# A change to a kernel

A Trainium2 kernel in Tile. Each change is traced through the code before it is run; then its result is given, and at the end why.

## The inputs

From the reference program:

~~~python
kernel_name = 'mk_sandwich_d2_jaxref_r8_bb7b89'
~~~

The reference program's inputs, by name, type and shape:

~~~text
L0_attn_hidden_states: float32 [4, 512, 256]
L0_attn_in_proj_w: float32 [4640, 256]
L0_attn_z_bias: float32 [256]
L0_attn_conv_w: float32 [4352, 4]
L0_attn_conv_b: float32 [4352]
L0_attn_D: float32 [32]
L0_attn_out_proj_w: float32 [256, 256]
L0_attn_norm1_w: float32 [256]
L0_attn_norm2_w: float32 [256]
L0_attn_gate_w: float32 [1024, 256]
L0_attn_up_w: float32 [1024, 256]
L0_attn_down_w: float32 [256, 1024]
L0_ffn_w_router: float32 [256, 8]
L0_ffn_w_fc: float32 [8, 256, 256]
L0_ffn_w_proj: float32 [8, 256, 256]
L1_attn_in_proj_w: float32 [512, 256]
L1_attn_gate_proj_w: float32 [512, 256]
L1_attn_out_proj_w: float32 [256, 512]
L1_attn_conv_weight: float32 [512, 4]
L1_attn_conv_bias: float32 [512]
L1_attn_dt_w: float32 [8, 64]
L1_attn_dt_b: float32 [8]
L1_attn_A_log: float32 [8, 64]
L1_attn_B: float32 [8, 64]
L1_attn_C: float32 [8, 64]
L1_attn_D: float32 [8, 64]
L1_ffn_gate: float32 [8, 256]
L1_ffn_expert_bias: float32 [8]
L1_ffn_w1: float32 [8, 128, 256]
L1_ffn_w2: float32 [8, 256, 128]
L1_ffn_w3: float32 [8, 128, 256]
L1_ffn_shared_w1: float32 [128, 256]
L1_ffn_shared_w2: float32 [256, 128]
L1_ffn_shared_w3: float32 [128, 256]
~~~

## The kernel

This version passes the check below. Lines that stand in the diff are not repeated here, as marked.

~~~python
from contextlib import ExitStack
import concourse.bass as bass
import concourse.tile as tile
from concourse import mybir
from concourse.masks import make_identity
from concourse._compat import with_exitstack
F32 = mybir.dt.float32
BF16 = mybir.dt.bfloat16
AF = mybir.ActivationFunctionType
ALU = mybir.AluOpType
AX = mybir.AxisListType
PSUM = bass.MemoryType.PSUM
B, L, DM = 4, 512, 256
P = 128
NC = L // P
NH = 32
NG = 8
EPS = 1e-5
NEG = -1e30
COLS = [
    ("norm1", 2), ("norm2", 2), ("zb", 2), ("cw", 34 * 4), ("cb", 34), ("D0", 2),
    ("cw1", 16), ("cb1", 4), ("alog", 4), ("B1", 4), ("C1", 4), ("D1", 4),
]
OFF, _o = {}, 0
for _n, _w in COLS:
    OFF[_n] = _o
    _o += _w
NCOL = _o
@with_exitstack
def tile_layers(
    ctx: ExitStack,
    tc: tile.TileContext,
    x_in: bass.AP,
    cols: bass.AP,
    w_in: bass.AP,
    w_out: bass.AP,
    w_gate: bass.AP,
    w_up: bass.AP,
    w_down: bass.AP,
    w_router: bass.AP,
    w_fc: bass.AP,
    w_proj: bass.AP,
    w1_in: bass.AP,
    w1_gate: bass.AP,
    w1_out: bass.AP,
    dt_w: bass.AP,
    dt_b: bass.AP,
    f_gate: bass.AP,
    f_bias: bass.AP,
    f_w1: bass.AP,
    f_w3: bass.AP,
    f_w2: bass.AP,
    s_w1: bass.AP,
    s_w3: bass.AP,
    s_w2: bass.AP,
    out: bass.AP,
):
# ... lines 58 to 67 stand in the diff
        xs.append(xt)
    nc.sync.dma_start(out=xs[0], in_=x_in[0].rearrange("(c p) d -> p c d", p=P))
    col = base.tile([P, NCOL], F32, tag="col", name="col")
    nc.sync.dma_start(out=col, in_=cols)
    def cv(name, i=0):
# ... lines 73 to 89 stand in the diff
        for c in range(NC):
            V.bn_stats(st[:, c, :], src[:, c, :])
            V.bn_aggr(mv[:, c, :], st[:, c, :])
        return mv
    def rsqrt(src, tag):
        ve = small.tile([P, NC], F32, tag=tag + "e", name=tag + "e")
        V.tensor_scalar_add(ve, src, EPS)
        r = small.tile([P, NC], F32, tag=tag, name=tag)
        G.tensor_tensor(r, ve, nhalf, ALU.pow)
        return r
    def norm_to(dst, src, mv, r, c):
        V.tensor_scalar(dst, src, mv[:, c, 0:1], r[:, c : c + 1], ALU.subtract, ALU.mult)
    def transposed(dst, tiles, scale=None):
        for k in range(2):
            p = ps("pj")
            for c in range(NC):
                T.transpose(p[:, c * P : (c + 1) * P], tiles[c][:, k * P : (k + 1) * P], ident)
            if scale is None:
                S.copy(dst[:, k, :], p)
            else:
                S.activation(dst[:, k, :], p, AF.Copy, scale=scale(k))
    def layernorm_T(pool, b):
        mv = stats(xs[b])
        r = rsqrt(mv[:, :, 1], "rs")
        xn = pool.tile([P, NC, DM], F32, tag="n4", name="xn", bufs=3)
        for c in range(NC):
            norm_to(xn[:, c, :], xs[b][:, c, :], mv, r, c)
        xT = pool.tile([P, 2, L], F32, tag="xT", name="xT", bufs=2)
        transposed(xT, [xn[:, c, :] for c in range(NC)])
        return xT
    def add_layernorm(pool, b, r_sb):
        mv = stats(r_sb)
        r = rsqrt(mv[:, :, 1], "rs")
        for c in range(NC):
            o = pool.tile([P, DM], F32, tag="lno", name="lno", bufs=2)
            norm_to(o, r_sb[:, c, :], mv, r, c)
            V.tensor_tensor(xs[b][:, c, :], xs[b][:, c, :], o, ALU.add)
    def conv(dst, p, w, bias):
        S.activation(dst, p, AF.Identity, bias=bias, scale=w(3))
        for s in (1, 2, 3):
            V.scalar_tensor_tensor(dst[:, s:], p[:, : L - s], w(3 - s), dst[:, s:], ALU.mult, ALU.add)
    def log1p_exp(pool, z_ps, shape, tag, bias=None):
        e = pool.tile(shape, F32, tag=tag + "e", name=tag + "e", bufs=1)
        if bias is None:
            S.activation(e, z_ps, AF.Abs)
        else:
            S.activation(e, z_ps, AF.Abs, bias=bias)
        S.activation(e, e, AF.Exp, scale=-1.0)
        u = pool.tile(shape, F32, tag=tag + "u", name=tag + "u", bufs=1)
        V.tensor_scalar_add(u, e, 1.0)
        d = pool.tile(shape, F32, tag=tag + "d", name=tag + "d", bufs=1)
        V.scalar_tensor_tensor(d, u, -1.0, e, ALU.add, ALU.subtract)
        S.activation(u, u, AF.Ln)
        V.tensor_tensor(u, u, d, ALU.subtract)
        return u
    def top1(l, pool, tag):
        shape = [P, NC, 8]
        m = pool.tile([P, NC], F32, tag=tag + "m", name=tag + "m")
        V.tensor_reduce(m, l, AX.X, ALU.max)
        r = pool.tile(shape, F32, tag=tag + "r", name=tag + "r")
        V.tensor_tensor(r, l, m.unsqueeze(2).to_broadcast(shape), ALU.is_equal)
        V.tensor_tensor(r, r, rev.unsqueeze(1).to_broadcast(shape), ALU.mult)
        q = pool.tile([P, NC], F32, tag=tag + "q", name=tag + "q")
        V.tensor_reduce(q, r, AX.X, ALU.max)
        V.tensor_tensor(r, r, q.unsqueeze(2).to_broadcast(shape), ALU.is_equal)
        return m, r
    def top2(l, pool):
        m1, o1 = top1(l, pool, "ta")
        l2 = pool.tile([P, NC, 8], F32, tag="tl", name="tl")
        V.scalar_tensor_tensor(l2, o1, -3e38, l, ALU.mult, ALU.add)
        m2, o2 = top1(l2, pool, "tb")
        return m1, o1, m2, o2
    def router(xT, w):
        p = ps("pj")
        lg = p[:, : NC * 8].rearrange("p (c e) -> p c e", e=8)
        for c in range(NC):
            for k in range(2):
                T.matmul(lg[:, c, :], xT[:, k, c * P : (c + 1) * P], w[:, k, :], start=(k == 0), stop=(k == 1))
        return lg
    def weights_T(wt, pool):
        p = ps("pj")
        for c in range(NC):
            T.transpose(p[:8, c * P : (c + 1) * P], wt[:, c, :], ident)
        wT = pool.tile([8, L], F32, tag="wT", name="wT", bufs=2)
        S.copy(wT, p[:8, :])
        return wT
    def rows(pt):
        return pt.rearrange("p (c d) -> p c d", d=DM)
    h1s = [base.tile([P, NC, DM], F32, tag=f"h{b}", name=f"h{b}") for b in range(B)]
    ffw = base.tile([P, 2, 1024], F32, tag="ffg", name="ffg")
    ffu = base.tile([P, 2, 1024], F32, tag="ffu", name="ffu")
    ffd = base.tile([P, 8, DM], F32, tag="ffd", name="ffd")
# ... lines 182 to 187 stand in the diff
        load_win(0, 512)
        load_win(4608, 4640)
        for b in range(1, B):
            nc.scalar.dma_start(out=xs[b], in_=x_in[b].rearrange("(c p) d -> p c d", p=P))
        for g in range(NG):
            load_win(512 + g * 256, 768 + g * 256)
            load_win(2560 + g * 256, 2816 + g * 256)
        wo = w0.tile([P, 2, DM], F32, tag="wo", name="wo")
        nc.sync.dma_start(out=wo, in_=w_out)
        nc.sync.dma_start(out=ffw, in_=w_gate)
        nc.sync.dma_start(out=ffu, in_=w_up)
        nc.sync.dma_start(out=ffd, in_=w_down)
        tri_u = w0.tile([P, P], F32, tag="tri_u", name="tri_u")
        G.memset(tri_u, 1.0)
        G.affine_select(out=tri_u, in_=tri_u, compare_op=ALU.is_ge, fill=0.0, base=0,
                        pattern=[[1, P]], channel_multiplier=-1)
        tri_s = w0.tile([P, P], F32, tag="tri_s", name="tri_s")
        G.memset(tri_s, 1.0)
        G.affine_select(out=tri_s, in_=tri_s, compare_op=ALU.is_gt, fill=0.0, base=0,
# ... lines 207 to 233 stand in the diff
            mv = stats(x)
            r = rsqrt(mv[:, :, 1], "rs")
            q = small.tile([P, NC], F32, tag="q", name="q")
            V.tensor_tensor(q, mv[:, :, 1], r, ALU.mult)
            V.tensor_tensor(q, q, r, ALU.mult)
            r2 = rsqrt(q, "rq")
            V.tensor_tensor(r2, r2, r, ALU.mult)
            us = []
            for c in range(NC):
                norm_to(h0[:, c, :], x[:, c, :], mv, r, c)
                u = wk.tile([P, DM], F32, tag="u", name="u", bufs=4)
                norm_to(u, x[:, c, :], mv, r2, c)
                us.append(u)
            uT = wk.tile([P, 2, L], F32, tag="uT", name="uT", bufs=2)
            transposed(uT, us, lambda k: cv("norm1", k))
            def proj(col0, n=P):
                p = ps("pj")
                for k in range(2):
                    T.matmul(p[:n, :], win[:, k, col0 : col0 + n], uT[:, k, :], start=(k == 0), stop=(k == 1))
                return p
            p = ps("pj")
            dt = p[:, : NC * NH].rearrange("p (c h) -> p c h", h=NH)
            for c in range(NC):
                for k in range(2):
# ... lines 258 to 295 stand in the diff
                conv(BT, proj(512 + pr * P), lambda t: cv("cw", m * 4 + t), cv("cb", m))
# ... lines 297 to 377 stand in the diff
                    c = c2 * 2 + i
                    for k in range(2):
                        T.matmul(p[:, i * DM : (i + 1) * DM], gT[:, k, c * P : (c + 1) * P], wo[:, k, :],
                                 start=(k == 0), stop=(k == 1))
                V.tensor_tensor(h0[:, c2 * 2 : c2 * 2 + 2, :], h0[:, c2 * 2 : c2 * 2 + 2, :], rows(p), ALU.add)
    def store(b):
# ... lines 384 to 393 stand in the diff
    w1i = weight(w1_in, "w1i")
    w1g = weight(w1_gate, "w1g")
    w1o = weight(w1_out, "w1o")
    dtw = weight(dt_w, "dtw")
    dtb = weight(dt_b, "dtb")
    fg = weight(f_gate, "fg")
    fb = weight(f_bias, "fb")
    fw1 = weight(f_w1, "fw1", BF16)
    fw3 = weight(f_w3, "fw3", BF16)
    fw2 = weight(f_w2, "fw2", BF16)
    sw1 = weight(s_w1, "sw1")
    sw3 = weight(s_w3, "sw3")
    sw2 = weight(s_w2, "sw2")
    for b in range(B):
        h1 = h1s[b]
        mv = stats(h1)
        q = small.tile([P, NC], F32, tag="q", name="q")
        V.tensor_tensor(q, mv[:, :, 0], mv[:, :, 0], ALU.mult)
        V.tensor_tensor(q, q, mv[:, :, 1], ALU.add)
        r = rsqrt(q, "rs")
        v = wk.tile([P, NC, DM], F32, tag="n4", name="v", bufs=3)
        for c in range(NC):
            V.tensor_scalar_mul(v[:, c, :], h1[:, c, :], r[:, c : c + 1])
        vT = wk.tile([P, 2, L], F32, tag="xT", name="vT", bufs=2)
        transposed(vT, [v[:, c, :] for c in range(NC)], lambda k: cv("norm2", k))
        hT = [wk.tile([P, 4, L], F32, tag="q8", name=f"hT{i}", bufs=3) for i in range(2)]
        for f in range(8):
            gp, up = ps("cb"), ps("df")
            for p, w in ((gp, ffw), (up, ffu)):
                for k in range(2):
                    T.matmul(p, w[:, k, f * P : (f + 1) * P], vT[:, k, :], start=(k == 0), stop=(k == 1))
            sg = wk.tile([P, L], F32, tag="s2", name="sg", bufs=3)
            S.activation(sg, gp, AF.Silu)
            V.tensor_tensor(hT[f // 4][:, f % 4, :], sg, up, ALU.mult)
        for c2 in range(2):
            p = ps("pj")
            for i in range(2):
                c = c2 * 2 + i
                for f in range(8):
                    T.matmul(p[:, i * DM : (i + 1) * DM], hT[f // 4][:, f % 4, c * P : (c + 1) * P], ffd[:, f, :],
                             start=(f == 0), stop=(f == 7))
            V.tensor_tensor(h1[:, c2 * 2 : c2 * 2 + 2, :], h1[:, c2 * 2 : c2 * 2 + 2, :], rows(p), ALU.add)
        add_layernorm(wk, b, h1)
    def route0(b):
        xT = layernorm_T(wk, b)
        lg = small.tile([P, NC, 8], F32, tag="lg", name="lg")
        V.tensor_copy(lg, router(xT, wr))
        m1, o1, m2, o2 = top2(lg, small)
        V.tensor_tensor(m2, m2, m1, ALU.subtract)
        e = small.tile([P, NC], F32, tag="e", name="e")
        S.activation(e, m2, AF.Exp)
        p1 = small.tile([P, NC], F32, tag="p1", name="p1")
        V.tensor_scalar_add(p1, e, 1.0)
        V.reciprocal(p1, p1)
        V.tensor_tensor(e, e, p1, ALU.mult)
        shape = [P, NC, 8]
        V.tensor_tensor(o1, o1, p1.unsqueeze(2).to_broadcast(shape), ALU.mult)
        V.tensor_tensor(o2, o2, e.unsqueeze(2).to_broadcast(shape), ALU.mult)
        V.tensor_tensor(o1, o1, o2, ALU.add)
        return xT, weights_T(o1, wk)
    nxt = route0(0)
    for b in range(B):
        xT, wT = nxt
        if b + 1 < B:
            nxt = route0(b + 1)
        acc = [ps("cb"), ps("cb"), ps("df"), ps("df")]
        pend = []
        def flush(n):
            while len(pend) > n:
                i, h = pend.pop(0)
                for c in range(NC):
                    T.matmul(acc[c][:, :DM], h[:, c * P : (c + 1) * P], pj[:, i // 2, i % 2, :],
                             start=(i == 0), stop=(i == 15))
        for e in range(8):
            wb = ps("y")
            T.matmul(wb, sel8[:, e, :], wT, start=True, stop=True)
            wbs = wk.tile([P, L], F32, tag="a2", name="wbs", bufs=2)
            S.copy(wbs, wb)
            for d in range(2):
                p = ps("pj")
                for k in range(2):
                    T.matmul(p, fc[:, e, k, d * P : (d + 1) * P], xT[:, k, :], start=(k == 0), stop=(k == 1))
                rl = wk.tile([P, L], F32, tag="s2", name="rl", bufs=3)
                S.activation(rl, p, AF.Relu)
                h = wk.tile([P, L], F32, tag="h", name="h", bufs=4)
                V.tensor_tensor(h, rl, wbs, ALU.mult)
                V.tensor_tensor(h, h, rl, ALU.mult)
                pend.append((e * 2 + d, h))
                flush(1)
        flush(0)
        rsb = wk.tile([P, NC, DM], F32, tag="n4", name="rsb", bufs=3)
        for c in range(NC):
            S.copy(rsb[:, c, :], acc[c][:, :DM])
        add_layernorm(wk, b, rsb)
    sel2 = w2.tile([8, 4, 2, 64], F32, tag="sel2", name="sel2")
    G.memset(sel2, 1.0)
    G.affine_select(out=sel2, in_=sel2, compare_op=ALU.is_equal, fill=0.0, base=0,
                    pattern=[[-2, 4], [-1, 2], [0, 64]], channel_multiplier=1)
    An = w2.tile([P, 4], F32, tag="An", name="An")
    S.activation(An, col[:, OFF["alog"] : OFF["alog"] + 4], AF.Exp)
    V.tensor_scalar_mul(An, An, -1.0)
    for b in range(B):
        xT = layernorm_T(wk, b)
        X = wk.tile([P, 4, L], F32, tag="q8", name="X", bufs=3)
        Gt = wk.tile([P, 4, L], F32, tag="q8", name="Gt", bufs=3)
        for m in range(4):
            p = ps("pj")
            for k in range(2):
                T.matmul(p, w1i[:, k, m * P : (m + 1) * P], xT[:, k, :], start=(k == 0), stop=(k == 1))
            cx = wk.tile([P, L], F32, tag="s2", name="cx", bufs=3)
            conv(cx, p, lambda t, m=m: cv("cw1", m * 4 + t), cv("cb1", m))
            S.activation(X[:, m, :], cx, AF.Silu)
        dp = ps("y")
        for m in range(4):
            T.matmul(dp[:8, :], dtw[:, m, :], X[:, m, :], start=(m == 0), stop=(m == 3))
        dts = wk.tile([8, L], F32, tag="dts", name="dts", bufs=1)
        l1p = log1p_exp(wk, dp[:8, :], [8, L], "sq", bias=dtb)
        V.tensor_scalar(dts, dp[:8, :], dtb, 0.0, ALU.add, ALU.max)
        V.tensor_tensor(dts, dts, l1p, ALU.add)
        for m in range(4):
            p = ps("pj")
            for k in range(2):
                T.matmul(p, w1g[:, k, m * P : (m + 1) * P], xT[:, k, :], start=(k == 0), stop=(k == 1))
            S.activation(Gt[:, m, :], p, AF.Sigmoid)
        cm = wk.tile([P, 4, L], F32, tag="q8", name="cm", bufs=3)
        for m in range(4):
            db = ps("cb")
            T.matmul(db, sel2[:, m, :, :].rearrange("p a c -> p (a c)"), dts, start=True, stop=True)
            a = wk.tile([P, L], F32, tag="a2", name="a", bufs=2)
            S.activation(a, db, AF.Exp, scale=An[:, m : m + 1])
            u = wk.tile([P, L], F32, tag="h", name="uu", bufs=4)
            V.scalar_tensor_tensor(u, db, cv("B1", m), X[:, m, :], ALU.mult, ALU.mult)
            s = wk.tile([P, L], F32, tag="h", name="ss", bufs=4)
            V.tensor_tensor_scan(s, a, u, 0.0, ALU.mult, ALU.add)
            t = wk.tile([P, L], F32, tag="h", name="t", bufs=4)
            S.activation(t, X[:, m, :], AF.Copy, scale=cv("D1", m))
            V.scalar_tensor_tensor(t, s, cv("C1", m), t, ALU.mult, ALU.add)
            G.tensor_tensor(cm[:, m, :], t, Gt[:, m, :], ALU.mult)
        rsb = wk.tile([P, NC, DM], F32, tag="n4", name="rsb", bufs=3)
        for c2 in range(2):
            p = ps("df")
            for i in range(2):
                c = c2 * 2 + i
                for m in range(4):
                    T.matmul(p[:, i * DM : (i + 1) * DM], cm[:, m, c * P : (c + 1) * P], w1o[:, m, :],
                             start=(m == 0), stop=(m == 3))
            S.copy(rsb[:, c2 * 2 : c2 * 2 + 2, :], rows(p))
        add_layernorm(wk, b, rsb)
    def route1(b):
        xT = layernorm_T(wk, b)
        sc = small.tile([P, NC, 8], F32, tag="lg", name="sg")
        S.activation(sc, router(xT, fg), AF.Sigmoid)
        sel = small.tile([P, NC, 8], F32, tag="sel", name="sel")
        V.tensor_tensor(sel, sc, fb.unsqueeze(1).to_broadcast([P, NC, 8]), ALU.add)
        _, o1, _, o2 = top2(sel, small)
        V.tensor_tensor(o1, o1, o2, ALU.add)
        V.tensor_tensor(o1, o1, sc, ALU.mult)
        return xT, weights_T(o1, wk)
    nxt = route1(0)
    for b in range(B):
        xT, wT = nxt
        if b + 1 < B:
            nxt = route1(b + 1)
        def gated(dst, w1, w3, rhs):
            gp, up = ps("cb"), ps("df")
            for p, w in ((gp, w1), (up, w3)):
                for k in range(2):
                    T.matmul(p, w[:, k, :], rhs[:, k, :], start=(k == 0), stop=(k == 1))
            sg = wk.tile([P, L], F32, tag="s2", name="sg", bufs=3)
            S.activation(sg, gp, AF.Silu)
            V.tensor_tensor(dst, sg, up, ALU.mult)
        hs = wk.tile([P, L], F32, tag="hs", name="hs")
        gated(hs, sw1, sw3, xT)
        he = wk.tile([P, 8, L], BF16, tag="q8", name="he", bufs=3)
        for e in range(8):
            wb = ps("y")
            T.matmul(wb, sel8[:, e, :], wT, start=True, stop=True)
            xb = wk.tile([P, 2, L], BF16, tag="xb", name="xb", bufs=2)
            V.tensor_tensor(xb, xT, wb.unsqueeze(1).to_broadcast([P, 2, L]), ALU.mult)
            gated(he[:, e, :], fw1[:, e, :, :], fw3[:, e, :, :], xb)
        rsb = wk.tile([P, NC, DM], F32, tag="n4", name="rsb", bufs=3)
        for c2 in range(2):
            p = ps("pj")
            for i in range(2):
                c = c2 * 2 + i
                o = p[:, i * DM : (i + 1) * DM]
                T.matmul(o, hs[:, c * P : (c + 1) * P], sw2, start=True, stop=False)
                for e in range(8):
                    T.matmul(o, he[:, e, c * P : (c + 1) * P], fw2[:, e, :], start=False, stop=(e == 7))
            S.copy(rsb[:, c2 * 2 : c2 * 2 + 2, :], rows(p))
        add_layernorm(wk, b, rsb)
        store(b)
def _arranged(i):
    import numpy as np
    def f(n):
        return np.asarray(i[n])
    def kt(w, k):
        return np.ascontiguousarray(w.reshape(k, P, -1).transpose(1, 0, 2))
# ... lines 592 to 604 stand in the diff
            cols(f(z + "A_log").reshape(-1)),
            cols(f(z + "B").reshape(-1)),
            cols(f(z + "C").reshape(-1)),
            cols(f(z + "D").reshape(-1)),
        ],
        axis=1,
    )
    dtw = f(z + "dt_w")
    placed = np.zeros((P, 4, 8), dtw.dtype)
    for h in range(8):
        r = (h % 2) * 64
        placed[r : r + 64, h // 2, h] = dtw[h]
    g = "L1_ffn_"
    per_expert = lambda w: np.ascontiguousarray(w.reshape(8, 2, P, -1).transpose(2, 0, 1, 3))
# ... lines 619 to 625 stand in the diff
        "w_down": kt(f(a + "down_w").T, 8),
        "w_router": kt(f("L0_ffn_w_router"), 2),
        "w_fc": per_expert(f("L0_ffn_w_fc")),
        "w_proj": per_expert(f("L0_ffn_w_proj")),
        "w1_in": kt(f(z + "in_proj_w").T, 2),
        "w1_gate": kt(f(z + "gate_proj_w").T, 2),
        "w1_out": kt(f(z + "out_proj_w").T, 4),
        "dt_w": placed,
        "dt_b": np.ascontiguousarray(f(z + "dt_b").reshape(8, 1)),
        "f_gate": kt(f(g + "gate").T, 2),
        "f_bias": np.ascontiguousarray(np.broadcast_to(f(g + "expert_bias"), (P, 8))),
        "f_w1": per_expert(f(g + "w1").transpose(0, 2, 1)),
        "f_w3": per_expert(f(g + "w3").transpose(0, 2, 1)),
        "f_w2": np.ascontiguousarray(f(g + "w2").transpose(2, 0, 1)),
        "s_w1": kt(f(g + "shared_w1").T, 2),
        "s_w3": kt(f(g + "shared_w3").T, 2),
        "s_w2": np.ascontiguousarray(f(g + "shared_w2").T),
    }
def kernel(**inputs):
    import numpy as _np
    import concourse.bacc as _bacc
    import concourse.tile as _tile
    from concourse import mybir as _mybir
    from concourse.bass_utils import run_bass_kernel_spmd as _run
    nc = _bacc.Bacc("TRN2", target_bir_lowering=False, num_devices=1)
    arrays, args = {}, []
    for name, a in _arranged(inputs).items():
        a = _np.ascontiguousarray(a)
        arrays[f"in_{name}_dram"] = a
        args.append(nc.dram_tensor(f"in_{name}_dram", a.shape, _mybir.dt.from_np(a.dtype), kind="ExternalInput").ap())
    o = nc.dram_tensor("out_0_dram", (B, L, DM), _mybir.dt.float32, kind="ExternalOutput").ap()
    with _tile.TileContext(nc) as tc:
        tile_layers(tc, *args, o)
    r = _run(nc, [arrays], core_ids=[0])
    return r.results[0]["out_0_dram"]
~~~

## The check

Each version is built for the chip and then run in the instruction-level simulator with its race detector on. The run must end, and the outputs must be finite and agree with the reference within bounds. A version can fail by a data race, a semaphore race, a deadlock, NaN or inf, wrong values, a read of memory that it has not written, or a refusal by the build. The simulator fills memory that was never written with NaN and refuses most reads of bytes that still belong to an earlier tile. Tile gives a tile its slot at its first write; tiles of one tag take their slots in the order in which the code first writes them, while other ready work may be reordered; a deadlock over slots is found when the kernel is built.

## Change 1, to the kernel above

~~~diff
--- before.py
+++ after.py
@@ -58,10 +58,12 @@
     nc = tc.nc
     V, S, G, T = nc.vector, nc.scalar, nc.gpsimd, nc.tensor
     base = ctx.enter_context(tc.tile_pool(name="base", bufs=1))
-    psum = ctx.enter_context(tc.tile_pool(name="psum", bufs=1, space=PSUM))
     small = ctx.enter_context(tc.tile_pool(name="small", bufs=2))
-    def ps(tag):
-        return psum.tile([P, 512], F32, tag=tag, name=f"ps_{tag}", bufs={"pj": 3, "cb": 2, "df": 2, "y": 1}[tag])
+    banks = [None]
+    held = {"pj": 3, "cb": 2, "df": 2, "y": 1}
+    def ps(tag, n=1):
+        bufs = 1 if n > 1 or tag in ("yA", "yB") else min(held[tag], 2 if banks[0].name == "psum0" else 9)
+        return banks[0].tile([P, n * 512], F32, tag=tag, name=f"ps_{tag}", bufs=bufs)
     xs = []
     for b in range(B):
         xt = base.tile([P, NC, DM], F32, tag=f"x{b}", name=f"x{b}")
@@ -73,17 +75,11 @@
         return col[:, OFF[name] + i : OFF[name] + i + 1]
     ident = base.tile([P, P], F32, tag="ident", name="ident")
     make_identity(nc, ident)
-    identb = base.tile([P, P], BF16, tag="identb", name="identb")
-    V.tensor_copy(identb, ident)
     nhalf = base.tile([P, NC], F32, tag="nhalf", name="nhalf")
     G.memset(nhalf, -0.5)
     rev = base.tile([P, 8], F32, tag="rev", name="rev")
     for i in range(8):
         G.memset(rev[:, i : i + 1], float(8 - i))
-    sel8 = base.tile([8, 8, P], F32, tag="sel8", name="sel8")
-    G.memset(sel8, 1.0)
-    G.affine_select(out=sel8, in_=sel8, compare_op=ALU.is_equal, fill=0.0, base=0,
-                    pattern=[[-1, 8], [0, P]], channel_multiplier=1)
     def stats(src):
         st = small.tile([P, NC, 6], F32, tag="st", name="st")
         mv = small.tile([P, NC, 2], F32, tag="mv", name="mv")
@@ -182,6 +178,7 @@
     with ExitStack() as c1:
         w0 = c1.enter_context(tc.tile_pool(name="w0", bufs=1))
         wk = c1.enter_context(tc.tile_pool(name="wk0", bufs=1))
+        banks[0] = c1.enter_context(tc.tile_pool(name="psum0", bufs=1, space=PSUM))
         win = w0.tile([P, 2, 4640], F32, tag="win", name="win")
         def load_win(a, z):
             nc.sync.dma_start(out=win[:, :, a:z], in_=w_in[:, :, a:z])
@@ -207,27 +204,42 @@
                         pattern=[[-1, P]], channel_multiplier=1)
         ones = w0.tile([P, P], F32, tag="ones", name="ones")
         G.memset(ones, 1.0)
-        maskb = w0.tile([P, 4, P], BF16, tag="maskb", name="maskb")
+        maskb = w0.tile([P, P], BF16, tag="maskb", name="maskb")
         G.memset(maskb, 0.0)
         G.affine_select(out=maskb, in_=maskb, compare_op=ALU.is_ge, fill=NEG, base=0,
-                        pattern=[[0, 4], [1, P]], channel_multiplier=-1)
-        bd = w0.tile([P, 2], F32, tag="bd", name="bd")
-        G.memset(bd, 0.0)
-        G.memset(bd[0:64, 0:1], 1.0)
-        G.memset(bd[64:128, 1:2], 1.0)
-        Ld = w0.tile([P, NC, P], F32, tag="Ld", name="Ld")
-        G.memset(Ld, 1.0)
-        G.affine_select(out=Ld, in_=Ld, compare_op=ALU.is_equal, fill=0.0, base=-32,
-                        pattern=[[-1, NC], [0, P]], channel_multiplier=1)
-        Rd = w0.tile([P, NH, P], F32, tag="Rd", name="Rd")
-        G.memset(Rd, -1.0)
-        G.affine_select(out=Rd, in_=Rd, compare_op=ALU.is_equal, fill=0.0, base=0,
-                        pattern=[[-1, NH], [0, P]], channel_multiplier=1)
-        ctz = []
-        for i in range(4):
-            z = w0.tile([P, 2, L], F32, tag=f"ctz{i}", name=f"ctz{i}")
+                        pattern=[[1, P]], channel_multiplier=-1)
+        identb = w0.tile([P, P], BF16, tag="identb", name="identb")
+        V.tensor_copy(identb, ident)
+        bdm = w0.tile([P, 4, 8], F32, tag="bdm", name="bdm")
+        G.memset(bdm, 0.0)
+        for q in range(4):
+            e = q % 2
+            G.memset(bdm[e * 64 : (e + 1) * 64, q, :], 1.0)
+        St = w0.tile([P, 16, P], F32, tag="St", name="St")
+        G.memset(St, 1.0)
+        G.affine_select(out=St[0:64], in_=St[0:64], compare_op=ALU.is_equal, fill=0.0, base=0,
+                        pattern=[[-1, 16], [0, P]], channel_multiplier=1)
+        G.affine_select(out=St[64:128], in_=St[64:128], compare_op=ALU.is_equal, fill=0.0, base=-16,
+                        pattern=[[-1, 16], [0, P]], channel_multiplier=1)
+        alP = w0.tile([P, NC, 100], F32, tag="alP", name="alP")
+        G.memset(alP, 0.0)
+        for o in (32, 96):
+            for c in range(NC):
+                G.memset(alP[0:1, c, o + c : o + c + 1], -1.0)
+        selE = w0.tile([32, 2, P], F32, tag="selE", name="selE")
+        G.memset(selE, 1.0)
+        for k in range(2):
+            G.affine_select(out=selE[:, k, :], in_=selE[:, k, :], compare_op=ALU.is_equal, fill=0.0, base=-8 * k,
+                            pattern=[[-4, 2], [-16, 2], [-1, 4], [0, 8]], channel_multiplier=1)
+        xz = w0.tile([P, 2, NC, 4, 4, 32], F32, tag="xz", name="xz")
+        G.memset(xz, 0.0)
+        Hz = []
+        for m in range(4):
+            z = w0.tile([P, 3, 4, 32], F32, tag=f"Hz{m}", name=f"Hz{m}")
             G.memset(z, 0.0)
-            ctz.append(z)
+            Hz.append(z)
+        eA = w0.tile([P, 2, 4, 4, 8, 3], F32, tag="eA", name="eA")
+        G.memset(eA, 0.0)
         for b in range(B):
             x = xs[b]
             h0 = h1s[b]
@@ -258,38 +270,56 @@
                     T.matmul(dt[:, c, :], uT[:, k, c * P : (c + 1) * P], win[:, k, 4608:4640],
                              start=(k == 0), stop=(k == 1))
             l1p = log1p_exp(wk, p[:, : NC * NH], [P, NC * NH], "sp")
-            al = wk.tile([P, NC * NH], F32, tag="al", name="al", bufs=2)
-            V.tensor_scalar(al, p[:, : NC * NH], 0.0, -1.0, ALU.max, ALU.mult)
-            V.tensor_tensor(al, al, l1p, ALU.subtract)
+            al = wk.tile([P, NC, NH], F32, tag="al", name="al", bufs=1)
+            alf = al.rearrange("p c h -> p (c h)")
+            V.tensor_scalar(alf, p[:, : NC * NH], 0.0, -1.0, ALU.max, ALU.mult)
+            V.tensor_tensor(alf, alf, l1p, ALU.subtract)
+            for o in (0, 64):
+                for e in range(2):
+                    G.tensor_copy(alP[:, :, o + e * 16 : o + e * 16 + 16].rearrange("p c (a m) -> p c a m", m=4),
+                                  al.rearrange("p c (a e m) -> p c a e m", e=2, m=4)[:, :, :, e, :])
             p = ps("pj")
             for i, m in enumerate((tri_u, tri_s, ones)):
-                T.matmul(p[:, i * P : (i + 1) * P], m, al, start=True, stop=True)
-            ee = wk.tile([P, 3, NC, NH], F32, tag="ee", name="ee", bufs=2)
+                T.matmul(p[:, i * P : (i + 1) * P], m, alf, start=True, stop=True)
+            ee = wk.tile([P, 3, NC, NH], F32, tag="ee", name="ee", bufs=1)
             S.activation(ee.rearrange("p a c h -> p (a c h)"), p[:, : 3 * P], AF.Exp)
             p = ps("pj")
             for c in range(NC):
-                T.matmul(p[:NH, c * P : (c + 1) * P], al[:, c * NH : (c + 1) * NH], tri_u, start=True, stop=True)
-            V.tensor_copy(Ld[0:NH].rearrange("p c i -> p (c i)"), p[:NH, :])
-            for c in range(NC):
-                nc.sync.dma_start(out=Rd[32 + c : 33 + c, :, :], in_=Ld[0:NH, c, :])
+                T.matmul(p[:100, c * P : (c + 1) * P], alP[:, c, :], tri_u, start=True, stop=True)
+            Mv = wk.tile([P, L], F32, tag="Mv", name="Mv", bufs=2)
+            V.tensor_copy(Mv[:100], p[:100, :])
+            for o in (0, 64):
+                r0 = o + (o // 64) * 16
+                for c in range(NC):
+                    nc.sync.dma_start(out=St[o + 32 + c : o + 33 + c, :, :], in_=Mv[r0 : r0 + 16, c * P : (c + 1) * P])
+            for c in (1, 2):
+                for k in range(2):
+                    G.tensor_copy(eA[:, k, :, :, :, c].rearrange("p m q d -> p q m d"),
+                                  ee[:, 2, c, k * 16 : (k + 1) * 16].rearrange("p (q m) -> p q m", m=4)
+                                  .unsqueeze(3).to_broadcast([P, 4, 4, 8]))
+            ebT = wk.tile([P, 2, L], F32, tag="ebT", name="ebT", bufs=1)
+            for k in range(2):
+                p = ps("pj")
+                T.matmul(p, selE[:, k, :], Mv[0:32, :], start=True, stop=True)
+                S.activation(ebT[:, k, :], p, AF.Exp)
             zT = wk.tile([P, 2, L], F32, tag="zT", name="zT")
             for k in range(2):
                 p = proj(k * P)
                 S.activation(zT[:, k, :], p, AF.Silu, bias=cv("zb", k))
             xcT = wk.tile([P, 2, L], F32, tag="xcT", name="xcT")
-            xtok = wk.tile([P, NC, DM], F32, tag="xtok", name="xtok")
+            xd = wk.tile([P, 2, 3, 16, 8], F32, tag="xd", name="xd")
             for k in range(2):
                 p = proj(256 + k * P)
                 conv(xcT[:, k, :], p, lambda t, k=k: cv("cw", k * 4 + t), cv("cb", k))
                 p = ps("pj")
                 for c in range(NC):
                     T.transpose(p[:, c * P : (c + 1) * P], xcT[:, k, c * P : (c + 1) * P], ident)
-                S.copy(xtok[:, :, k * P : (k + 1) * P], p.rearrange("p (c d) -> p c d", d=P))
-            xd = wk.tile([P, 3 * NH, 8], F32, tag="xd", name="xd")
-            V.tensor_tensor(xd, xtok[:, 0:3, :].rearrange("p c (h e) -> p (c h) e", e=8),
-                            ee[:, 1, 0:3, :].rearrange("p c h -> p (c h)").unsqueeze(2).to_broadcast([P, 3 * NH, 8]),
-                            ALU.mult)
-            ysb = wk.tile([P, NC, DM], F32, tag="ysb", name="ysb")
+                V.tensor_tensor(xd[:, k], p[:, : 3 * P].rearrange("p (c h e) -> p c h e", h=16, e=8),
+                                ee[:, 1, 0:3, k * 16 : (k + 1) * 16].unsqueeze(3).to_broadcast([P, 3, 16, 8]),
+                                ALU.mult)
+                for m in range(4):
+                    S.copy(xz[:, k, :, :, m, m * 8 : (m + 1) * 8].rearrange("p c q d -> p (c q) d"),
+                           p.rearrange("p (a m d) -> p a m d", m=4, d=8)[:, :, m, :])
             def load_pair(pr):
                 BT = wk.tile([P, L], F32, tag="BT", name="BT", bufs=4)
                 m = 2 + pr
@@ -297,81 +327,68 @@
                 CT = wk.tile([P, L], F32, tag="CT", name="CT", bufs=4)
                 m2 = 18 + pr
                 conv(CT, proj(2560 + pr * P), lambda t: cv("cw", m2 * 4 + t), cv("cb", m2))
-                cz = ctz[pr % 4]
-                G.tensor_copy(cz[0:64, 0, :], CT[0:64, :])
-                G.tensor_copy(cz[64:128, 1, :], CT[64:128, :])
                 p = ps("pj")
                 for c in range(3):
                     T.transpose(p[:, c * P : (c + 1) * P], BT[:, c * P : (c + 1) * P], ident)
-                bt = wk.tile([P, 3, P], F32, tag="bt", name="bt", bufs=4)
+                bt = wk.tile([P, 3, P], F32, tag="bt", name="bt", bufs=3)
                 S.copy(bt.rearrange("p c d -> p (c d)"), p[:, : 3 * P])
-                return BT, CT, cz, bt
-            def scores(g, c, pairs):
-                df = ps("df")
-                T.matmul(df, Ld[:, c, :], Rd[:, g * 4 : g * 4 + 4, :].rearrange("p h i -> p (h i)"),
-                         start=True, stop=False)
-                T.matmul(df, identb, maskb.rearrange("p h i -> p (h i)"), start=False, stop=True)
-                cb = ps("cb")
-                for i, (BT, _, cz, _) in enumerate(pairs):
-                    T.matmul(cb[:, i * 256 : (i + 1) * 256].rearrange("p (e i) -> p e i", e=2),
-                             BT[:, c * P : (c + 1) * P], cz[:, :, c * P : (c + 1) * P], start=True, stop=True)
-                sc = wk.tile([P, 512], F32, tag="sc", name="sc", bufs=3)
+                return BT, CT, bt
+            def scores(pair, BT, CT):
+                df, cb = ps("df", 2), ps("cb", 2)
+                for e in range(2):
+                    T.matmul(df[:, e * L : (e + 1) * L], identb,
+                             maskb.unsqueeze(1).to_broadcast([P, NC, P]), start=True, stop=False)
+                for e in range(2):
+                    T.matmul(df[:, e * L : (e + 1) * L], St[e * 64 : e * 64 + 36, pair, :],
+                             Mv[e * 64 : e * 64 + 36, :], start=False, stop=True)
+                for c in range(NC):
+                    for e in range(2):
+                        T.matmul(cb[:, e * L + c * P : e * L + (c + 1) * P],
+                                 BT[e * 64 : (e + 1) * 64, c * P : (c + 1) * P],
+                                 CT[e * 64 : (e + 1) * 64, c * P : (c + 1) * P], start=True, stop=True)
+                sc = wk.tile([P, 2 * L], F32, tag="sc", name="sc", bufs=3)
                 S.activation(sc, df, AF.Exp)
                 V.tensor_tensor(sc, sc, cb, ALU.mult)
                 return sc
-            def group(g, pairs):
+            def states(k, m, pairs):
                 p = ps("pj")
                 for c in range(3):
                     for i in range(2):
-                        o = (c * 2 + i) * 16
-                        T.matmul(p[:, o : o + 16], pairs[i][3][:, c, :],
-                                 xd[:, c * NH + g * 4 + i * 2 : c * NH + g * 4 + i * 2 + 2, :].rearrange("p h e -> p (h e)"),
+                        T.matmul(p[:, i * 48 : (i + 1) * 48].rearrange("p (e d c) -> p c e d", d=8, c=3)[:, c],
+                                 pairs[i][2][:, c, :],
+                                 xd[:, k, c].rearrange("p (i e m) d -> p i e m d", e=2, m=4)[:, i, :, m, :],
                                  start=True, stop=True)
-                H = wk.tile([P, 3, 32], F32, tag="H", name="H", bufs=2)
-                V.tensor_tensor(H.rearrange("p c (i e d) -> p (c i) e d", i=2, e=2),
-                                p[:, :96].rearrange("p (a e d) -> p a e d", a=6, e=2),
-                                bd.unsqueeze(1).unsqueeze(3).to_broadcast([P, 6, 2, 8]), ALU.mult)
-                for c in (1, 2):
-                    t = wk.tile([P, 32], F32, tag="Ht", name="Ht", bufs=2)
-                    V.tensor_tensor(t.rearrange("p (h d) -> p h d", d=8),
-                                    H[:, c - 1, :].rearrange("p (h d) -> p h d", d=8),
-                                    ee[:, 2, c, g * 4 : g * 4 + 4].unsqueeze(2).to_broadcast([P, 4, 8]), ALU.mult)
-                    V.tensor_tensor(H[:, c, :], H[:, c, :], t, ALU.add)
-                y = ps("y")
-                nxt = scores(g, 0, pairs)
-                for c in range(NC):
-                    sc = nxt
-                    if c + 1 < NC:
-                        nxt = scores(g, c + 1, pairs)
-                    if c > 0:
-                        for i in range(2):
-                            o = 128 + c * 32 + i * 16
-                            T.matmul(y[:, o : o + 16], pairs[i][1][:, c * P : (c + 1) * P],
-                                     H[:, c - 1, i * 16 : (i + 1) * 16], start=True, stop=True)
-                    for h in range(4):
-                        o = c * 32 + h * 8
-                        T.matmul(y[:, o : o + 8], sc[:, h * P : (h + 1) * P],
-                                 xtok[:, c, (g * 4 + h) * 8 : (g * 4 + h + 1) * 8], start=True, stop=True)
-                yi = wk.tile([P, 3, 4, 8], F32, tag="yi", name="yi", bufs=2)
-                V.tensor_tensor(yi, y[:, 160:256].rearrange("p (c h d) -> p c h d", c=3, h=4),
-                                ee[:, 0, 1:4, g * 4 : g * 4 + 4].unsqueeze(3).to_broadcast([P, 3, 4, 8]), ALU.mult)
-                S.copy(ysb[:, 0, g * 32 : (g + 1) * 32], y[:, 0:32])
-                V.tensor_tensor(ysb[:, 1:4, g * 32 : (g + 1) * 32],
-                                y[:, 32:128].rearrange("p (c d) -> p c d", c=3),
-                                yi.rearrange("p c h d -> p c (h d)"), ALU.add)
+                H = wk.tile([P, 4, 8, 3], F32, tag="H", name="H", bufs=2)
+                V.tensor_tensor_scan(H.rearrange("p q d c -> p (q d c)"),
+                                     eA[:, k, m].rearrange("p q d c -> p (q d c)"), p[:, :96], 0.0, ALU.mult, ALU.add)
+                V.tensor_tensor(Hz[m][:, :, :, m * 8 : (m + 1) * 8], H.rearrange("p q d c -> p c q d"),
+                                bdm.unsqueeze(1).to_broadcast([P, 3, 4, 8]), ALU.mult)
+            gT = wk.tile([P, 2, L], F32, tag="gT", name="gT")
+            order = [(k, m) for k in range(2) for m in range(4)]
             nxt = [load_pair(0), load_pair(1)]
-            for g in range(NG):
+            for g, (k, m) in enumerate(order):
                 cur = nxt
+                if m == 0:
+                    yA, yB = ps("yA"), ps("yB")
+                scs = [scores(k * 8 + i * 4 + m, cur[i][0], cur[i][1]) for i in range(2)]
+                states(k, m, cur)
                 if g + 1 < NG:
                     nxt = [load_pair(2 * g + 2), load_pair(2 * g + 3)]
-                group(g, cur)
-            gT = wk.tile([P, 2, L], F32, tag="xd", name="gT")
-            for k in range(2):
-                p = ps("pj")
                 for c in range(NC):
-                    T.transpose(p[:, c * P : (c + 1) * P], ysb[:, c, k * P : (k + 1) * P], ident)
-                V.scalar_tensor_tensor(gT[:, k, :], xcT[:, k, :], cv("D0", k), p, ALU.mult, ALU.add)
-                G.tensor_tensor(gT[:, k, :], gT[:, k, :], zT[:, k, :], ALU.mult)
+                    for q in range(4):
+                        T.matmul(yA[q * 32 : (q + 1) * 32, c * P : (c + 1) * P], xz[:, k, c, q, m, :],
+                                 scs[q // 2][:, (q % 2) * L + c * P : (q % 2) * L + (c + 1) * P],
+                                 start=(m == 0 and c == 0), stop=(m == 3 and c == 3), skip_group_check=True)
+                for c in range(1, NC):
+                    for q in range(4):
+                        T.matmul(yB[q * 32 : (q + 1) * 32, c * P : (c + 1) * P], Hz[m][:, c - 1, q, :],
+                                 cur[q // 2][1][:, c * P : (c + 1) * P],
+                                 start=(m == 0 and c == 1), stop=(m == 3 and c == 3), skip_group_check=True)
+                if m == 3:
+                    V.scalar_tensor_tensor(gT[:, k, :], xcT[:, k, :], cv("D0", k), yA, ALU.mult, ALU.add)
+                    V.tensor_tensor(ebT[:, k, P:], ebT[:, k, P:], yB[:, P:], ALU.mult)
+                    G.tensor_tensor(gT[:, k, P:], gT[:, k, P:], ebT[:, k, P:], ALU.add)
+                    G.tensor_tensor(gT[:, k, :], gT[:, k, :], zT[:, k, :], ALU.mult)
             for c2 in range(2):
                 p = ps("pj")
                 for i in range(2):
@@ -384,10 +401,15 @@
         nc.sync.dma_start(out=out[b].rearrange("(c p) d -> p c d", p=P), in_=xs[b])
     w2 = ctx.enter_context(tc.tile_pool(name="w2", bufs=1))
     wk = ctx.enter_context(tc.tile_pool(name="wk2", bufs=1))
+    banks[0] = ctx.enter_context(tc.tile_pool(name="psum", bufs=1, space=PSUM))
     def weight(src, tag, dt=F32):
         t = w2.tile(list(src.shape), dt, tag=tag, name=tag)
         (nc.sync if dt == F32 else nc.gpsimd).dma_start(out=t, in_=src)
         return t
+    sel8 = w2.tile([8, 8, P], F32, tag="sel8", name="sel8")
+    G.memset(sel8, 1.0)
+    G.affine_select(out=sel8, in_=sel8, compare_op=ALU.is_equal, fill=0.0, base=0,
+                    pattern=[[-1, 8], [0, P]], channel_multiplier=1)
     wr = weight(w_router, "wr")
     fc = weight(w_fc, "fc")
     pj = weight(w_proj, "pjw")
@@ -592,13 +614,17 @@
     def cols(v):
         return v.reshape(-1, P).T
     a, z = "L0_attn_", "L1_attn_"
+    o = np.arange(2048).reshape(2, 2, 2, 4, 64).transpose(0, 3, 1, 2, 4).reshape(-1)
+    o = np.concatenate([np.arange(256), 256 + o, 2304 + o])
+    w_in = f(a + "in_proj_w")
+    w_in = np.concatenate([w_in[:256], w_in[256:4608][o], w_in[4608:]])
     packed = np.concatenate(
         [
             cols(f(a + "norm1_w")),
             cols(f(a + "norm2_w")),
             cols(f(a + "z_bias")),
-            f(a + "conv_w").reshape(34, P, 4).transpose(1, 0, 2).reshape(P, 136),
-            cols(f(a + "conv_b")),
+            f(a + "conv_w")[o].reshape(34, P, 4).transpose(1, 0, 2).reshape(P, 136),
+            cols(f(a + "conv_b")[o]),
             cols(np.repeat(f(a + "D"), 8)),
             f(z + "conv_weight").reshape(4, P, 4).transpose(1, 0, 2).reshape(P, 16),
             cols(f(z + "conv_bias")),
@@ -619,7 +645,7 @@
     return {
         "x": f(a + "hidden_states"),
         "cols": np.ascontiguousarray(packed),
-        "w_in": kt(f(a + "in_proj_w").T, 2),
+        "w_in": kt(w_in.T, 2),
         "w_out": kt(f(a + "out_proj_w").T, 2),
         "w_gate": kt(f(a + "gate_w").T, 2),
         "w_up": kt(f(a + "up_w").T, 2),
~~~

### Trace

1. Hunks in order.
- `ps` becomes a call on `banks[0]`, with widths of `n` banks. The pool `psum0` serves phase 0 and `psum` serves the rest.
- `sel8` moves to `w2` and `identb` to `w0`.
- `Ld`, `Rd`, `ctz` and `bd` go. `bdm`, `St`, `alP`, `selE`, `xz`, `Hz` and `eA` come.
- `al` is regrouped into `alP`, `Mv` replaces `Ld`, and DMAs fill rows of `St`. `ebT` is added and `xd` is rebuilt from PSUM.
- `scores`, `states`, `yA` and `yB` replace `group`. The output arrives already transposed.
- On the host, `o` permutes the B and C channels of `w_in`, `conv_w` and `conv_b`.

2. PSUM space. Phase 0 uses `pj` min(3,2)=2 banks, `df` 2, `cb` 2, `yA` 1 and `yB` 1, which is 8 of 8. Tags `yA` and `yB` never index `held`, because the condition short-circuits. Later tags are 3+2+2+1=8, and `psum0` leaves with `c1` before `psum` opens. `y` is not requested in phase 0. The sum is exact and fits.

3. SBUF space in phase 0 is tight, so in bytes.
- `base`: xs 16384, h 16384, ff 24576, col 864, ident 512, nhalf and rev 64 = 58784.
- `small`: 1120 per set, times 2 = 2240.
- `w0`: win 37120, wo 2048, three masks 1536, maskb and identb 512, bdm 128, St 8192, alP 1600, selE 1024, xz 16384, Hz 6144, eA 3072 = 77760.
- `wk0`: u 4096, uT 8192, sp 1536, al 512, ee 1536, Mv 4096, ebT 4096, zT 4096, xcT 4096, xd 3072, BT 8192, CT 8192, bt 4608, sc 12288, H 768, gT 4096 = 73472.
- Total 212256 against about 212,800. It fits by about 550 bytes; a few hidden constants would still fit.

4. Head order. Does the pair index agree everywhere? `alP` column e*16+a*4+m takes head a*8+e*4+m. Host `reshape(2,2,2,4,64).transpose(0,3,1,2,4)` gives order k,m,i,e, so block pr=k*8+m*2+i holds e=0,1. The loop has g=k*4+m and loads 2g and 2g+1, the same pr. `scores(k*8 + i*4 + m)` means a=2k+i, the same heads. For g=5 (k=1, m=1), i=1: pr=11, row 13, heads 25 and 29; q=2 and 3 give 16+q*4+m = 25 and 29. They agree. Both `w_in[256:4608]` and the 4352 conv rows take the same `o`.

5. Decay differences. `Mv` row 32+c is -1 in chunk c and 0 in the others, since alP token 0 under `tri_u` reaches every i. `St` rows 0..15 select `pair`; `St[64:128]` with base -16, counted from the slice's first partition, selects rows 80..95, where `Mv` has e=1. The DMA source `r0` is 0 or 80. So df[j,i] = cs_i - cs_j, plus the mask. Rows 36..63 are not read (K=36). `Mv[:100]` covers 0..35 and 64..99, so nothing unwritten enters. The DMA shapes [1,16,128] from [16,128] have the removed Rd transfer's form.

6. Are row tiles a bank hazard? `St[64:100]` and `BT[64:128]` run in another row tile than their e=0 partners. Their outputs start at `e * L` = 512 fp32, which is the next bank. The Trainium skill's PSUM page forbids different row tiles of one tiling mode in one bank × quadrant; here e selects the bank, so the rule is kept. The mask matmul starts each bank once and the `St` matmul accumulates on it.

7. `maskb.unsqueeze(1).to_broadcast([P, NC, P])` is a [P,4,128] moving operand against a flat 512-column output. Element counts match and a source may step by 0. Whether the builder compares ranks is not visible. The same holds for `selE[:, k, :]`, a flat 128, with a four-part pattern whose product is 2*2*4*8=128. These remain small risks.

8. Accumulation into `yA`. Each q writes partitions q*32..q*32+31. At m=0, c=0 each quadrant gets its own start. The PSUM page gives the cleared region as bank × quadrants written, so q=1's start leaves q=0's bits. At c=1..3 bits are clear and data is overwritten; at m=1..3 all accumulates. In `xz` only columns m*8..m*8+7 are nonzero, so row q*32+m*8+d is channel (q*4+m)*8+d. For `yB` the start is at c=1, and columns 0..127 stay unwritten; the reader is `yB[:, P:]`. That closes the NaN question.

9. `states`. Output offset i*48+e*24+d*3+c fills all 96 columns. Individual starts clear bits, not data, so earlier columns survive. The scan computes eA*state+p; eA at c=0 is zero from memset, so each (q,d) restarts; c=1,2 carry `ee[:, 2, c]`, the old recurrence. `bdm` zeroes the half of the partitions belonging to the other e. Only one scan input is PSUM. `Hz[m]` is rewritten only in columns m*8..m*8+7, the rest staying zero.

10. `ebT`: selE row 16e+8k+4i+m maps to partition (i*8+e*4+m)*8+d, which matches `alP` and the channel order. K=32 reads `Mv[0:32]`, all written. The output is xc*D + yA + exp(cs)*yB, then times zT. The old code added the same terms; there `y` and `yi` were added before a transpose.

11. Engine legality. The GpSimd copies touch `alP`, `al`, `eA` and `ee`, all SBUF; the last GpSimd ops touch `gT`, `ebT` and `zT`. `yA` and `yB` are read on VectorE, one PSUM input each. ScalarE reads two banks of `df`, which the advanced details page allows on trn2. Slices start at 0, 32, 64 or 96, except the single-row and 16-row DMA slices, which are not engine operands.

12. Slots. BT and CT hold 2 current + 2 next = 4. `bt` has 3, and `states` comes before the next loads. `sc` has 3: the second of g+1 waits for g's first, freed by `yA` matmuls written earlier. `yA` at k=1 waits for the k=0 epilogue, also earlier. `df` and `cb` with one slot only serialise. `pj` with two never needs three live. No cycle appears.

13. Moved names. `sel8` is written in `w2` before its use in phase 2. `identb` is written before `scores`. The old readers of `xtok`, `ysb`, `Ld` and `Rd` are all removed. Tile derives the waits for rewriting `St`, `alP`, `eA` and `xz` per batch.

14. Weighing. No fault was followed to a failure. The riskiest new access is the four-quadrant accumulation in `yA`, closed by `start=(m == 0 and c == 0)` per q and the per-quadrant clearing. What remains is builder strictness (operand ranks, the affine pattern, about 550 bytes of room, `banks[0].name`). The forecast is a pass.

Verdict before the run: it passes the check (chance of passing: 80 in 100).

### Result

The version passed the check. It also gave the right result on a Trainium2 chip.

## Why change 1 passed

A near version produced NaN or inf:

~~~text
NonfiniteError: dt.float32@ps_df_367_set:[[1024, 128], [1, 1024]]_acted has 125 nonfinite elements, 0.095367431640625%
~~~

From that version to this one:

~~~diff
--- before.py
+++ after.py
@@ -17,4 +17,5 @@
 NG = 8
 EPS = 1e-5
+NEG = -1e30
 COLS = [
     ("norm1", 2), ("norm2", 2), ("zb", 2), ("cw", 34 * 4), ("cb", 34), ("D0", 2),
@@ -204,4 +205,10 @@
         ones = w0.tile([P, P], F32, tag="ones", name="ones")
         G.memset(ones, 1.0)
+        maskb = w0.tile([P, P], BF16, tag="maskb", name="maskb")
+        G.memset(maskb, 0.0)
+        G.affine_select(out=maskb, in_=maskb, compare_op=ALU.is_ge, fill=NEG, base=0,
+                        pattern=[[1, P]], channel_multiplier=-1)
+        identb = w0.tile([P, P], BF16, tag="identb", name="identb")
+        V.tensor_copy(identb, ident)
         bdm = w0.tile([P, 4, 8], F32, tag="bdm", name="bdm")
         G.memset(bdm, 0.0)
@@ -330,6 +337,9 @@
                 df, cb = ps("df", 2), ps("cb", 2)
                 for e in range(2):
+                    T.matmul(df[:, e * L : (e + 1) * L], identb,
+                             maskb.unsqueeze(1).to_broadcast([P, NC, P]), start=True, stop=False)
+                for e in range(2):
                     T.matmul(df[:, e * L : (e + 1) * L], St[e * 64 : e * 64 + 36, pair, :],
-                             Mv[e * 64 : e * 64 + 36, :], start=True, stop=True)
+                             Mv[e * 64 : e * 64 + 36, :], start=False, stop=True)
                 for c in range(NC):
                     for e in range(2):
@@ -339,6 +349,4 @@
                 sc = wk.tile([P, 2 * L], F32, tag="sc", name="sc", bufs=3)
                 S.activation(sc, df, AF.Exp)
-                G.affine_select(out=sc, in_=sc, compare_op=ALU.is_ge, fill=0.0, base=0,
-                                pattern=[[0, 2 * NC], [1, P]], channel_multiplier=-1)
                 V.tensor_tensor(sc, sc, cb, ALU.mult)
                 return sc
~~~

The place where the near version broke is `S.activation(sc, df, AF.Exp)`. `Mv` holds running sums of `al`, which is never positive, so `df[j,i]` = cs_i - cs_j is positive for i < j and can pass the fp32 range of exp within a 128-token chunk. Those entries must be masked or otherwise bounded before the exponential. `maskb` keeps 0 where i >= j and `NEG` (-1e30) elsewhere. The `identb` matmul puts it into each `df` bank with `start=True`, and the `St` matmul adds to it with `start=False`, so exp gives 0 there.

The near version started `df` with the `St` matmul alone and zeroed the triangle afterwards with `G.affine_select` on `sc`. Its message names the activation result of `ps_df`, shaped 128 by 1024, with 125 nonfinite elements (125/131072 = 0.0954%). The select would have replaced entries of that triangle, but the check stops at the inf itself. The message does not print where the 125 lie, but the added mask changes `df` only in that triangle, and the version with it passed. The rule comes from the message together with the code. The kernel before the change had the same protection: `identb` times `maskb` inside `df`. The version also gave the right result on a chip.

The trace in hindsight. The forecast was right. Steps 5 and 6 come nearest to the deciding place: step 5 has cs_i - cs_j "plus the mask", and step 6 has the mask matmul starting each bank and the `St` matmul accumulating. Neither asks how large the unmasked difference gets before exp, so the overflow risk was met but not weighed, and step 14 names the `yA` accumulation as riskiest instead. The byte total 212256, the 8 banks and the g=5 heads 25 and 29 recount correctly. The result settles the doubts of steps 7 and 14: the broadcast `maskb` operand, the four-part `selE` pattern, `banks[0].name` and the tight SBUF total were accepted by the build.

To carry over. When a change rewrites a masked exponential of cumulative decay differences, check that the mask is added before the exp, since a select afterwards does not stop inf from appearing on the way.
